# A change to a kernel

A Trainium2 kernel in raw Bass. Each change is traced through the code before it is run; then its result is given, and at the end why.

## The inputs

From the reference program:

~~~python
kernel_name = 'mk_adj_ffn_d1_adj_r2_2e9622'
_drawn_inputs = setup_inputs
def setup_inputs(seed: int=0):
    np.random.seed(seed)
    _w = jnp.asarray
    def _rec_inputs():
        import jax
        import jax.numpy as jnp
        _gk = jax.random.key(seed)
        x = -0.0005207 + 1.001 * jax.random.normal(jax.random.fold_in(_gk, 1), (64, 128, 128), jnp.float32)
        _w = (1.0 + jnp.arange(128, dtype=jnp.float32)) ** (-0.5)
        _w = _w / _w.mean()
        _pij = jnp.clip(0.0625 * _w[:, None] * _w[None, :], 0.0, 1.0)
        _a = jax.random.uniform(jax.random.fold_in(_gk, 2), (64, 128, 128)) < _pij
        adj = _a.astype(jnp.int32)
        return (x, adj)
    x, adj = _rec_inputs()
    def _L0_gnn_setup():
        import jax, jax.numpy as jnp
        import numpy as np
        ALPHA = 0.2
        NEG_INF = -9000000000000000.0
        key = jax.random.key(seed)
        k_h, k_adj, k_W, k_a = jax.random.split(key, 4)
        B, N, Din, Dout = (8, 512, 128, 128)
        h = jax.random.normal(k_h, (B, N, Din), dtype=jnp.float32)
        adj = jax.random.randint(k_adj, (B, N, N), 0, 2, dtype=jnp.int32)
        W = jax.random.normal(k_W, (Dout, Din), dtype=jnp.float32) * (1.0 / np.sqrt(Din))
        lim = np.float32(1.414 * np.sqrt(6.0 / (2 * Dout + 1)))
        a = jax.random.uniform(k_a, (2 * Dout, 1), dtype=jnp.float32, minval=-lim, maxval=lim)
        return {'h': h, 'adj': adj, 'W': W, 'a': a}
    _L0_gnn_all = _L0_gnn_setup()
    _L0_gnn_in = {k: v for k, v in _L0_gnn_all.items() if k in ('W', 'a')}
    del _L0_gnn_all
    def _L0_ffn_setup():
        import jax, jax.numpy as jnp
        import numpy as np
        D_MODEL = 128
        N_EXPERTS = 16
        HIDDEN = 256
        SCALE = 0.02
        key = jax.random.key(seed)
        ks = jax.random.split(key, 5)
        x = jax.random.normal(ks[0], (4, 4096, D_MODEL), dtype=jnp.float32)
        gate_w = jax.random.normal(ks[1], (D_MODEL, N_EXPERTS), dtype=jnp.float32) * SCALE
        gate_b = jnp.zeros((N_EXPERTS,), dtype=jnp.float32)
        w1 = jax.random.normal(ks[2], (N_EXPERTS, D_MODEL, HIDDEN), dtype=jnp.float32) * SCALE
        w2 = jax.random.normal(ks[3], (N_EXPERTS, D_MODEL, HIDDEN), dtype=jnp.float32) * SCALE
        w3 = jax.random.normal(ks[4], (N_EXPERTS, HIDDEN, D_MODEL), dtype=jnp.float32) * SCALE
        return {'x': x, 'gate_w': gate_w, 'gate_b': gate_b, 'w1': w1, 'w2': w2, 'w3': w3}
    _L0_ffn_all = _L0_ffn_setup()
    _L0_ffn_in = {k: v for k, v in _L0_ffn_all.items() if k in ('gate_w', 'gate_b', 'w1', 'w2', 'w3')}
    del _L0_ffn_all
    return {'x': x, 'adj': adj, 'L0_gnn_W': _L0_gnn_in['W'], 'L0_gnn_a': _L0_gnn_in['a'], 'L0_ffn_gate_w': _L0_ffn_in['gate_w'], 'L0_ffn_gate_b': _L0_ffn_in['gate_b'], 'L0_ffn_w1': _L0_ffn_in['w1'], 'L0_ffn_w2': _L0_ffn_in['w2'], 'L0_ffn_w3': _L0_ffn_in['w3']}
def setup_inputs(seed=0):
    import zlib
    import numpy as np
    out = dict(_drawn_inputs(seed))
    spreads = {'L0_ffn_gate_b': (0.0, 0.8)}
    factors = {'L0_ffn_gate_w': 8.0, 'L0_ffn_w1': 8.0, 'L0_ffn_w2': 8.0, 'L0_ffn_w3': 8.0}
    for name, (base, spread) in spreads.items():
        noise = np.random.default_rng([zlib.crc32(name.encode()), seed]).standard_normal(out[name].shape)
        drawn = base * np.exp(spread * noise) if base else spread * noise
        out[name] = jnp.asarray(drawn.astype(out[name].dtype))
    for name, factor in factors.items():
        out[name] = (out[name] * factor).astype(out[name].dtype)
    return out
~~~

## The kernel

This version passes the check below. Parts that the changes do not touch are left out, as marked.

~~~python
import concourse.bass as bass
from concourse import mybir
from contextlib import ExitStack
F32 = mybir.dt.float32
BF16 = mybir.dt.bfloat16
I32 = mybir.dt.int32
U32 = mybir.dt.uint32
ALU = mybir.AluOpType
ACT = mybir.ActivationFunctionType
AX = mybir.AxisListType
def gat_moe_kernel(nc: bass.Bass, x, adj, gnn_w, gnn_a, gate_w, gate_b, w1, w2, w3, out):
    NG, N, D = x.shape
    P = 128
    assert N == P and D == P
    GG = 4
    NI = NG // GG
    NE = gate_w.shape[1]
# ... lines 18 to 21 left out
    QT = 4
    SIZES = (3, 3, 2, 3, 2, 3)
    BG = max(SIZES)
    BT = BG * GG
    NB = len(SIZES)
    assert sum(SIZES) == NI
    EARLY = 3
    WARM = 12
    FIRST = [sum(SIZES[:b]) for b in range(NB + 1)]
    NL = 2
    NTA = (FIRST[EARLY] * GG - NE) // QT * QT
    NT = -(-(NG + NE - 1) // QT) * QT
# ... lines 34 to 42 stand in the diff
    ZBLK = NE * RBLK
    XROWS = (ZBLK + 1) * P
    NOWHERE = 2 * XROWS
    xs = [nc.dram_tensor(f"sorted_rows{c}", (XROWS, DW), F32, kind="Internal").ap() for c in range(NL)]
    ctx = ExitStack()
    with ctx:
        def sb(name, shape, dt=F32):
            return ctx.enter_context(nc.sbuf_tensor(name, shape, dt))
        def sem(name):
            return ctx.enter_context(nc.semaphore(name))
        R = sb("R", [P, NG, DW])
        W12 = sb("W12", [P, NE * 2 * HID])
        W3 = sb("W3", [P, NE * HC * D])
        LG = sb("LG", [P, NG, NE])
        ROW = sb("ROW", [P, NG], U32)
        EID = sb("EID", [1, NL * NT + 2 * QT], I32)
        BLK = sb("BLK", [1, NL * NT], I32)
        PADS = sb("PADS", [1, NL * NE], I32)
        ident = sb("ident", [P, P])
        before = sb("before", [P, P])
        before_bf = sb("before_bf", [P, P], BF16)
        rest_bf = sb("rest_bf", [P, P], BF16)
        ones_bf = sb("ones_bf", [P, P], BF16)
        barred = sb("barred", [P, P], BF16)
        e_before = sb("e_before", [P, NE, NE])
        e_rank = sb("e_rank", [P, NE])
# ... lines 69 to 76 stand in the diff
        pad = sb("pad", [P, DW])
        Wg = sb("Wg", [P, D])
        a12 = sb("a12", [P, 2])
        a12b = sb("a12b", [P, 2, P])
# ... lines 81 to 94 left out
        h = sb("h", [P, 2, GG * D])
        hT = sb("hT", [P, 2, GG * N])
        em = sb("em", [P, GG * N])
        neg_max = sb("neg_max", [P, 2, GG])
        row_sum = sb("row_sum", [P, 2, GG])
        row_inv = sb("row_inv", [P, GG])
# ... lines 101 to 109 stand in the diff
        r_l2 = sb("r_l2", [P, TE])
        oh = sb("oh", [P, BT, NL, NE], BF16)
# ... lines 112 to 127 stand in the diff
        hidT = prob[:].rearrange("p a (k m) -> p (a k) m", m=HC * P)
        bank = [ctx.enter_context(nc.psum_tensor(f"bank{i}", [P, 512], F32)) for i in range(8)]
        loaded = [sem(f"loaded{i}") for i in range(2)]
        small_in = sem("small_in")
        weights_in = sem("weights_in")
        consts = sem("consts")
        const_steps = sem("const_steps")
        setup_v = sem("setup_v")
        setup_p = sem("setup_p")
        bn1, bn2, ag1, ag2 = sem("bn1"), sem("bn2"), sem("ag1"), sem("ag2")
        var1_ready, rstd1_ready = sem("var1_ready"), sem("rstd1_ready")
        var2_ready, rstd2_ready = sem("var2_ready"), sem("rstd2_ready")
        h_ready, h_turned, hT_ready = sem("h_ready"), sem("h_turned"), sem("hT_ready")
        e_done, wh_done, wh_ready = sem("e_done"), sem("wh_done"), sem("wh_ready")
        mask_ready, em_ready, lr_ready = sem("mask_ready"), sem("em_ready"), sem("lr_ready")
        max_ready, exp_done = sem("max_ready"), sem("exp_done")
        prob_turned, probT_ready, att_done = sem("prob_turned"), sem("probT_ready"), sem("att_done")
        inv_ready, x2_ready, shift_ready = sem("inv_ready"), sem("x2_ready"), sem("shift_ready")
        h2_ready, h2_turned, h2T_ready = sem("h2_ready"), sem("h2_turned"), sem("h2T_ready")
        logits_done, logits_ready = sem("logits_done"), sem("logits_ready")
        a_steps, b_steps, t_steps = sem("a_steps"), sem("b_steps"), sem("t_steps")
        r_diff, r_exp = sem("r_diff"), sem("r_exp")
        r_chosen, r_pos, r_read, r_fixed = sem("r_chosen"), sem("r_pos"), sem("r_read"), sem("r_fixed")
        rows_ready = sem("rows_ready")
        pads_ready, cols_ready, cols_turned, table_ready = sem("pads_ready"), sem("cols_ready"), sem("cols_turned"), sem("table_ready")
        dump_set = sem("dump_set")
# ... lines 154 to 159 stand in the diff
        w_in = [[sem(f"w_in{par}{k}") for k in range(2)] for par in range(2)]
        w_copied = sem("w_copied")
        sent = [sem(f"sent{i}") for i in range(RB)]
        block = ctx.enter_context(nc.Block())
        def later(n, least):
            return not isinstance(n, int) or n >= least
        def phases(iteration, choose, place, settle, beside):
            for i in range(NI + 4):
                steps = {k: 0 <= i - k < NI for k in range(-1, 5)}
                chosen = [b for b in range(NB) if i == FIRST[b + 1] + 4]
                iteration(i, i % 2, lambda k: steps[k], chosen=chosen[0] if chosen else None)
                beside(i)
                for b in range(NB - 1):
                    if i == FIRST[b + 1] + 4:
                        place(b)
                    if i == FIRST[b + 1] + 5:
                        settle(b)
                    if i == FIRST[b + 1] + 3:
                        choose(b)
            choose(NB - 1)
        def values(engine, table, first, n, most):
            _, got = nc.values_load_multi_w_load_instructions(
                table[0:1, bass.ds(first, n)], engines=(engine,), min_val=0, max_val=most,
                skip_runtime_bounds_check_because="counted over the experts and their rows")
            return list(got)
        def experts(engine, q):
            return values(engine, EID, q * QT, QT, NE - 1)
        def out_bank(c, at, k):
# ... lines 188 to 202 stand in the diff
        @block.sync
        def _(sp):
            def load_group(i, par):
                if later(i, 2):
                    sp.wait_ge(mask_ready, i - 1)
                    sp.wait_ge(bn1, i - 1)
                sp.dma_start(R[:, bass.ds(i * GG, GG), D:2 * D], x_v[:, bass.ds(i * GG, GG), :]).then_inc(loaded[par], 16)
                sp.dma_start(adj_t[:, par, :].rearrange("p (g m) -> p g m", g=GG),
                             adj_v[:, bass.ds(i * GG, GG), :]).then_inc(loaded[par], 16)
            w12 = W12[:].rearrange("p (e k h) -> p e k h", e=NE, k=2)
            def load_expert(e):
                for k, w in enumerate((w1, w2)):
                    sp.dma_start(w12[:, bass.ds(e, 1), k, :],
                                 w[bass.ds(e, 1), :, :].rearrange("e d h -> d e h")).then_inc(weights_in, 16)
                sp.dma_start(W3[:, bass.ds(e * (HC * D), HC * D)].rearrange("p (c o) -> p c o", c=HC),
                             w3[bass.ds(e, 1), :, :].rearrange("e (c p) o -> p (e c) o", p=P)).then_inc(weights_in, 16)
            load_group(0, 0)
            sp.dma_start(Wg[:], gnn_w).then_inc(small_in, 16)
            for k in range(2):
                sp.dma_start(a12[:, k:k + 1], gnn_a[k * D:(k + 1) * D, :]).then_inc(small_in, 16)
            sp.dma_start(gw[:], gate_w).then_inc(small_in, 16)
            sp.dma_start(gb[:], gate_b.rearrange("(o e) -> o e", o=1).broadcast_to([P, NE])).then_inc(small_in, 16)
            load_group(1, 1)
            with sp.Fori(0, (NI - 2) // 2) as r:
# ... lines 227 to 231 left out
                load_expert(e)
            sp.wait_ge(consts, 2)
            for c in range(NL):
# ... lines 235 to 244 stand in the diff
                        sp.wait_ge(up_done, q * QT + k - (2 * QT - 1))
                    sp.dma_start(w_t[:, par, k, :], W12[:, bass.ds(e * (2 * HID), 2 * HID)]).then_inc(w_in[par][k], 16)
# ... lines 247 to 264 stand in the diff
            sp.wait_ge(pads_ready, 1)
            for b in range(NE // QT):
                clear_pads(0, b * QT, pad_in[0])
            load_up(3, 1)
            for b in range(NE // QT):
                clear_pads(1, b * QT, pad_in[1])
            sp.wait_ge(table_ready, 2)
# ... lines 272 to 298 stand in the diff
            pe.wait_ge(const_steps, 7)
            for _ in range(WARM):
                nc.tensor.matmul(RT[:], ones_bf[:], ones_bf[:, 0:1].broadcast_to([P, GG * N]), start=True, stop=True)
# ... lines 302 to 304 left out
            nc.tensor.transpose(TH2[:, 0:P], Wg[:], ident[:])
            nc.tensor.matmul(TH2[:, P:2 * P], Wg[:], a12b[:, 0, :], start=True, stop=True)
            nc.tensor.matmul(TH2[:, 2 * P:3 * P], Wg[:], a12b[:, 1, :], start=True, stop=True).then_inc(setup_p, 1)
            Z = RT[:, 0:BT * NL * NE].rearrange("p (t c e) -> p t c e", c=NL, e=NE)
            def turn(dst, src, last):
                for g in range(GG):
                    ins = nc.tensor.transpose(dst[:, g * P:(g + 1) * P], src(g), ident[:])
                ins.then_inc(last, 1)
            def iteration(i, par, has=lambda k: True, chosen=None):
                if has(2):
                    j = i - 2
                    if later(j, 1):
# ... lines 317 to 384 left out
            def settle(b):
# ... lines 386 to 388 left out
                for t in range(1, nt):
                    n = min(t, keep)
                    nc.tensor.matmul(Z[:, 0:n], ones_bf[:], oh[:, t:t + 1].broadcast_to([P, n, NL, NE]),
# ... lines 392 to 394 left out
            def turn_table(l, into=RT):
                pe.wait_ge(cols_ready, l + 1)
                for m in range(2):
                    at, n = TABLE_AT[l][m], TABLE_N[l]
                    ins = nc.tensor.matmul(into[:, at:at + n], t_col[:, l, m:m + 1].broadcast_to([P, P]),
                                           ident[:, 0:n], start=(l > 0), stop=True, skip_group_check=True)
                ins.then_inc(cols_turned, 1)
            def beside(i):
                if i == FIRST[EARLY] + 6:
                    turn_table(0)
            phases(iteration, choose, place, settle, beside)
            XP, H, O = bank[0], bank[1:5], bank[5:5 + NO]
            pe.wait_ge(weights_in, 48 * NE)
# ... lines 408 to 417 stand in the diff
                    pe.wait_ge(w_in[par][k], (q - par) * 8 + (c * (NQ // 2) + 1) * 16)
                else:
                    pe.wait_ge(w_copied, qa * 2 + (k - 1))
                if k == 0:
                    pe.wait_ge(xT_ready, qa + 1)
                if c or later(q, 1):
# ... lines 424 to 428 left out
            def down(c, q, at, k, e):
                t = q * QT + (c * NT + k)
                o = O[out_bank(c, at, k)]
# ... lines 432 to 445 stand in the diff
                        e_last = experts(mybir.EngineType.PE, q + (c * NQ - 1))[QT - LAG:]
# ... lines 447 to 466 stand in the diff
            def iteration(i, par, has=lambda k: True, chosen=None):
                if has(2):
                    j = i - 2
                    act.wait_ge(prob_turned, j + 1)
                    if later(j, 1):
                        act.wait_ge(att_done, j)
                    nc.scalar.activation(probT[:], TP[:], ACT.Copy).then_inc(probT_ready, 1)
                if has(3):
                    k = i - 3
                    act.wait_ge(shift_ready, k + 1)
                    for g in range(GG):
                        row = R[:, bass.ds(k * GG + g, 1), :].rearrange("p a d -> p (a d)")
                        ins = nc.scalar.activation(row[:, 0:D], row[:, D:2 * D], ACT.Identity,
# ... lines 480 to 482 left out
                if chosen is not None:
                    exp_of(chosen)
                if has(0):
# ... lines 486 to 489 left out
                    act.wait_ge(loaded[par], 32 * (i // 2) + 32 if isinstance(i, int) else (i - par) * 16 + 32)
# ... lines 491 to 517 left out
            def exp_of(b):
                nt = SIZES[b] * GG
                act.wait_ge(r_diff, b + 1)
                nc.scalar.activation(r_e[:, 1, 0:nt], r_e[:, 0, 0:nt], ACT.Exp).then_inc(r_exp, 1)
# ... lines 522 to 531 left out
            XP, H = bank[0], bank[1:5]
            def copy_rows(c, q, par):
                qa = q + c * NQ
                act.wait_ge(xs_turned, qa + 1)
                if c or later(q, 2):
                    act.wait_ge(up_done, (qa - 1) * QT)
                nc.scalar.activation(xT[:, par, :], XP[:], ACT.Copy).then_inc(xT_ready, 1)
            def silu(t, k):
                act.wait_ge(up_done, t + 1)
                if later(t, QT):
                    act.wait_ge(hid_ready, t - (QT - 1))
                nc.scalar.activation(sil[:, k, :], H[k][:, 0:HC * P], ACT.Silu).then_inc(silu_ready, 1)
            def copy_up(k, par, e):
                nc.scalar.activation(w_t[:, par, k, :], W12[:, bass.ds(e * (2 * HID), 2 * HID)], ACT.Copy).then_inc(w_copied, 1)
            def up_experts(q):
                return values(mybir.EngineType.Activation, EID, q * QT + 2, 2, NE - 1)
            act.wait_ge(weights_in, 48 * NE)
            act.wait_ge(table_ready, 1)
# ... lines 550 to 576 stand in the diff
            V = nc.vector
            def carry():
                dve.wait_ge(const_steps, 18)
            def row(i, g):
                return R[:, bass.ds(i * GG + g, 1), D:2 * D].rearrange("p a d -> p (a d)")
# ... lines 582 to 588 left out
            def normalize(i, dst, col, batch_par):
                for g in range(GG):
                    ins = V.tensor_scalar(dst(g), row(i, g), mv[:, batch_par, col + g, 0:1],
                                          rstd[:, batch_par, col + g:col + g + 1], ALU.subtract, ALU.mult)
                return ins
            def add_eps(i, batch_par, col, ag, var):
                dve.wait_ge(ag, (i + 1) * GG)
                V.tensor_scalar(var_eps[:, batch_par, col:col + GG], mv[:, batch_par, col:col + GG, 1], EPS, None, ALU.add)\
                    .then_inc(var, 1)
            def first_stats(i, par):
                dve.wait_ge(loaded[par], 32 * (i // 2) + 32 if isinstance(i, int) else (i - par) * 16 + 32)
                return i
            def iteration(i, par, has=lambda k: True, chosen=None):
                if has(0):
# ... lines 603 to 605 left out
                    normalize(i, lambda g: h[:, par, g * D:(g + 1) * D], 0, 1 - par).then_inc(h_ready, 1)
                if has(1):
# ... lines 608 to 610 left out
                    V.scalar_tensor_tensor(lr[:, 1 - par, :], E[:], (1 + SLOPE) / 2, em[:], ALU.mult, ALU.add).then_inc(lr_ready, 1)
                if has(3):
                    dve.wait_ge(rstd2_ready, i - 2)
                    V.scalar_tensor_tensor(shift[:, 1 - par, :], mv[:, 1 - par, GG:2 * GG, 0], -1.0,
                                           rstd[:, 1 - par, GG:2 * GG], ALU.mult, ALU.mult).then_inc(shift_ready, 1)
# ... lines 616 to 669 left out
            def choose(b):
                link = chain(a_steps, b * A_STEPS)
                first, nt = FIRST[b] * GG, SIZES[b] * GG
                r_a, r_b, r_c = r_ab[:, 0:nt * NE], r_ab[:, TE:TE + nt * NE], r_l2[:, 0:nt * NE]
                dve.wait_ge(logits_ready, FIRST[b + 1])
# ... lines 675 to 687 left out
                V.tensor_tensor(r_e[:, 0, 0:nt], r_m[:, 1, 0:nt], r_m[:, 0, 0:nt], ALU.subtract).then_inc(r_diff, 1)
            def place(b):
                link = chain(b_steps, b * B_STEPS)
                first, nt = FIRST[b] * GG, SIZES[b] * GG
                tiles = bass.ds(first, nt)
                gate = [R[:, tiles, GATE + c:GATE + c + 1].rearrange("p t o -> p (t o)") for c in range(NL)]
                dve.wait_ge(r_exp, b + 1)
                link(V.tensor_scalar(r_e[:, 2, 0:nt], r_e[:, 1, 0:nt], 1.0, None, ALU.add))
                link(V.reciprocal(gate[0], r_e[:, 2, 0:nt]))
                V.tensor_tensor(gate[1], r_e[:, 1, 0:nt], gate[0], ALU.mult)
                dve.wait_ge(r_pos, b + 1)
                at = r_ab[:, 0:nt * NL * NE].rearrange("p (t c e) -> p t c e", c=NL, e=NE)
                V.tensor_tensor(at, oh[:, 0:nt], RT[:, 0:nt * NL * NE].rearrange("p (t c e) -> p t c e", c=NL, e=NE), ALU.mult)\
                    .then_inc(r_read, 1)
                dve.wait_ge(r_read, b + 1)
                link(V.tensor_reduce(r_row[:, 0:nt], at, AX.X, ALU.add))
                V.tensor_copy(ROW[:, tiles], r_row[:, 0:nt, 0])
                V.tensor_copy(R[:, tiles, ROW2].bitcast(U32), r_row[:, 0:nt, 1]).then_inc(rows_ready, 1)
            def settle(b):
                pass
            step = chain(t_steps, 0)
            def scaled(counts, offset, n):
                step(V.scalar_tensor_tensor(t_n[:, 0, 0:n], counts, 1.0 / P, offset, ALU.mult, ALU.subtract))
# ... lines 711 to 771 stand in the diff
            aggregate(1, 0, ag1)
            add_eps(0, 1, 0, ag1, var1_ready)
            dve.wait_ge(small_in, 80)
            for k in range(2):
                ins = V.tensor_copy(a12b[:, k, :], a12[:, k:k + 1].broadcast_to([P, P]))
# ... lines 777 to 779 left out
            place(NB - 1)
            count_rows()
            H, O = bank[1:5], bank[5:5 + NO]
            def gate_hidden(t, k):
                dve.wait_ge(silu_ready, t + 1)
# ... lines 785 to 796 stand in the diff
                def quad(q, at, nth, first=False, last=False):
                    t = q * QT + c * NT
# ... lines 799 to 814 stand in the diff
            g.memset(pad[:], 0.0).then_inc(consts, 1)
            g.memset(h2T[:, BT * NL * NE:GG * N], 0.0)
            g.iota(h2T[:, 0:BT * NL * NE].rearrange("p (t e) -> p t e", e=NE), pattern=[[0, BT * NL], [RBLK * P, NE]], base=0, channel_multiplier=0,
                   allow_small_or_imprecise_dtypes=True).then_inc(const_steps, 1)
            g.memset(half_neg[:], -0.5).then_inc(const_steps, 1)
            g.memset(ident[:], 0.0).then_inc(const_steps, 1)
# ... lines 821 to 824 left out
            g.affine_select(out=ident[:], in_=ident[:], compare_op=ALU.not_equal, fill=1.0, base=0,
# ... lines 826 to 832 left out
            g.tensor_scalar(rest_bf[:], before[:], -1.0, 1.0, ALU.mult, ALU.add).then_inc(const_steps, 1)
            g.tensor_scalar(barred[:], ident[:], -MASKED, None, ALU.mult).then_inc(const_steps, 1)
            g.iota(R[:, :, DEST].bitcast(I32), pattern=[[P, NG]], base=0, channel_multiplier=1)
            pool.wait_ge(consts, 1)
            g.iota(pad[:, ROW2:DEST + 1].bitcast(I32), pattern=[[0, 2]], base=NOWHERE, channel_multiplier=1).then_inc(consts, 1)
            g.iota(e_rank[:], pattern=[[-1, NE]], base=NE, channel_multiplier=0, allow_small_or_imprecise_dtypes=True).then_inc(const_steps, 1)
            g.iota(t_n[:, 0, :].rearrange("p (c e) -> p c e", e=NE), pattern=[[0, NL], [RBLK, NE]], base=0, channel_multiplier=0,
                   allow_small_or_imprecise_dtypes=True).then_inc(const_steps, 1)
# ... lines 841 to 848 stand in the diff
                pool.wait_ge(var, i + 1)
                if i >= 2:
                    pool.wait_ge(read, i - 1)
                g.tensor_tensor(rstd[:, par, col:col + GG], var_eps[:, par, col:col + GG], half_neg[:], ALU.pow).then_inc(rstd_done, 1)
            def dispatch(t):
                if t % GG == 0 and t // GG in FIRST:
                    pool.wait_ge(rows_ready, FIRST.index(t // GG) + 1)
                if t == FIRST[EARLY] * GG:
                    for q in range(NQA):
                        pool.wait_ge(xs_in[q], 16 * QT)
                pool.indirect_dma_start(xs[0], bass.IndirectOffsetOnAxis(ap=ROW[:, t:t + 1], axis=0),
                                        R[:, t, :], None).then_inc(dispatched_a if t < FIRST[EARLY] * GG else dispatched_b, 16)
# ... lines 861 to 871 left out
            for m in range(t, NG):
                if m - t in PACED:
                    pool.wait_ge(up_done, PACED[m - t])
# ... lines 875 to 887 stand in the diff
_OUTS = [((64, 128, 128), 'float32')]
def kernel(**inputs):
    import numpy as _np
# ... lines 891 to 905 left out
~~~

## The check

Each version is built for the chip and then run in the instruction-level simulator with its race detector on. The run must end, and the outputs must be finite and agree with the reference within bounds. A version can fail by a data race, a semaphore race, a deadlock, NaN or inf, wrong values, a read of memory that it has not written, or a refusal by the build. The simulator fills memory that was never written with NaN and refuses most reads of bytes that still belong to an earlier tile.

## Change 1, to the kernel above

~~~diff
--- before.py
+++ after.py
@@ -34,9 +34,12 @@
     NQA = NTA // QT
     NQ = NT // QT
     RB = 6
+    NQX = 3
     LAG, NO = 3, 3
     assert (NQ - 2) % RB == 0 and RB % 2 == 0 and NQA == RB - 2
+    NQH = -(-(FIRST[EARLY] * GG + NE) // QT)
     assert FIRST[EARLY] * GG >= RB * QT
+    assert NQH == 2 * RB and (RB + NQX + NQA) * QT <= NG
     ROW2, DEST, GATE = 2 * D, 2 * D + 1, 2 * D + 2
     DW = GATE + NL
     RBLK = NG + 1
@@ -69,8 +72,10 @@
         e_up = sb("e_up", [P, NL * NE])
         e_down = sb("e_down", [P, NL * NE])
         e_jump = sb("e_jump", [P, NE])
-        b_jump = sb("b_jump", [P, NE])
-        b_no = sb("b_no", [P, 1])
+        e_base = sb("e_base", [P, NL * NE])
+        b_jump = sb("b_jump", [P, 2 * NE])
+        s_jump = sb("s_jump", [P, NE])
+        b_no = sb("b_no", [P, NL])
         warm = sb("warm", [P, 1])
         tile_no = sb("tile_no", [P, 1])
         half_neg = sb("half_neg", [P, GG])
@@ -101,9 +106,9 @@
         prob = sb("prob", [P, 2, GG * N])
         probT = sb("probT", [P, GG * N])
         h2T = sb("h2T", [P, GG * N])
-        TABLE_N = (32, 64, 96)
-        TABLE_AT = ((384, 448), (128, 192), (256, 352))
-        TABLE_FIRST = (0, NTA, NT)
+        TABLE_N = (32, 64, 32, 96)
+        TABLE_AT = ((384, 448), (128, 192), (128, 192), (128, 224))
+        TABLE_FIRST = (0, NTA, NT, NT + NTA)
         TE = BT * NE
         r_m = sb("r_m", [P, 4, BT])
         r_ab = sb("r_ab", [P, 2 * TE])
@@ -112,16 +117,17 @@
         r_e = sb("r_e", [P, 3, BT])
         r_row = sb("r_row", [P, BT, NL])
         t_n = sb("t_n", [P, 3, NL * NE])
-        t_f = sb("t_f", [P, 3, NE])
+        t_full = sb("t_full", [P, NL, NE])
+        t_ceil = sb("t_ceil", [P, NL, NE])
         t_cut = sb("t_cut", [P, 2, NE])
-        t_used = sb("t_used", [P, NE])
-        t_step = sb("t_step", [P, NE])
-        t_left = sb("t_left", [P, NE])
+        t_used = sb("t_used", [P, NL, NE])
+        t_half = sb("t_half", [P, NE])
+        t_start = sb("t_start", [P, 2, NE])
+        t_left = sb("t_left", [P, 2, NE])
         t_ee = sb("t_ee", [P, NE, NE])
-        t_s = sb("t_s", [P, 3, 5, NE])
-        t_b = sb("t_b", [P, 3])
-        t_col = sb("t_col", [P, 3, 2])
-        rows = R[:, 0:RB * QT, :]
+        t_s = sb("t_s", [P, 4, 5, 2 * NE])
+        t_b = sb("t_b", [P, 4])
+        t_col = sb("t_col", [P, 4, 2])
         xT = sb("xT", [P, 2, QT * P])
         sil = hT[:].rearrange("p a (k m) -> p (a k) m", m=HC * P)
         w_t = sb("w_t", [P, 2, QT, 2 * HID])
@@ -154,6 +160,7 @@
         dispatched_a, dispatched_b = sem("dispatched_a"), sem("dispatched_b")
         pad_in = [sem(f"pad_in{c}") for c in range(NL)]
         xs_in = [sem(f"xs_in{i}") for i in range(RB)]
+        ahead_in, ahead_sent = sem("ahead_in"), sem("ahead_sent")
         xs_turned, xT_ready = sem("xs_turned"), sem("xT_ready")
         up_done, silu_ready, hid_ready = sem("up_done"), sem("silu_ready"), sem("hid_ready")
         down_done, row_ready = sem("down_done"), sem("row_ready")
@@ -188,15 +195,31 @@
             return (at % RB * QT + k + c * NT) % NO
         def uses(slot):
             return len(range(slot, NQ, RB))
-        def list_run(eng, quad, peel=False):
-            quad(0, 0, 0, first=True)
-            if peel:
-                for q in range(1, RB + 1):
-                    quad(q, q, 0)
-            with eng.Fori(1 if peel else 0, (NQ - 2) // RB) as r:
-                for at in range(1, RB + 1):
-                    quad(r * RB + at, at, r)
-            quad(NQ - 1, 1, (NQ - 2) // RB, last=True)
+        def sends(slot):
+            return 2 * uses(slot) - (1 if slot < NQA else 0)
+        def first_row(c, q, at):
+            if isinstance(q, int) and c == 0 and q >= NQ - NQX:
+                return (RB + q - (NQ - NQX)) * QT
+            if isinstance(q, int) and c == 1 and q < NQA:
+                return (RB + NQX + q) * QT
+            return at % RB * QT
+        def before_it(c, q, at):
+            if c == 1 and isinstance(q, int) and q == 0:
+                return 0, NQ - 1, 1
+            return c, q - 1, at + RB - 1
+        def behind_it(c, q, at, nth):
+            if c == 0 and q == NQ - 1:
+                return 1, 0, 0, 0
+            return c, q + 1, (at + 1) % RB, nth + (at + 1) // RB
+        def list_run(eng, quad, c):
+            quad(0, 0, 0, first=(c == 0))
+            for q in range(1, NQ - 1 if c == 0 else RB + 1):
+                quad(q, (q - 1) % RB + 1, (q - 1) // RB)
+            if c == 1:
+                with eng.Fori(1, (NQ - 2) // RB) as r:
+                    for at in range(1, RB + 1):
+                        quad(r * RB + at, at, r)
+            quad(NQ - 1, 1, (NQ - 2) // RB, last=(c == 1))
         x_v = x.rearrange("g n d -> n g d")
         adj_v = adj.rearrange("g n m -> n g m")
         out_rows = out.rearrange("g n d -> (g n) d")
@@ -235,10 +258,11 @@
                 sp.dma_start(xs[c][ZBLK * P:(ZBLK + 1) * P, :], pad[:]).then_inc(dump_set, 16)
             def load_quad(c, q, slot, nth):
                 blocks = values(mybir.EngineType.SP, BLK, q * QT + c * NT, QT, ZBLK)
-                if later(nth, 1):
-                    sp.wait_ge(sent[slot], (nth + c * uses(slot)) * (16 * QT))
+                at = first_row(c, q, slot)
+                if later(nth, 1) and at < RB * QT:
+                    sp.wait_ge(sent[slot], nth * (16 * QT) if c == 0 else (nth + (sends(slot) - uses(slot))) * (16 * QT))
                 for k in range(QT):
-                    sp.dma_start(rows[:, slot * QT + k, :], xs[c][bass.ds(blocks[k] * P, P), :]).then_inc(xs_in[slot], 16)
+                    sp.dma_start(R[:, at + k, :], xs[c][bass.ds(blocks[k] * P, P), :]).then_inc(xs_in[slot], 16)
             def load_up(q, par):
                 for k, e in enumerate(values(mybir.EngineType.SP, EID, q * QT, 2, NE - 1)):
                     if later(q, 2):
@@ -247,18 +271,22 @@
             def clear_pads(c, first, signal):
                 for at in values(mybir.EngineType.SP, PADS, c * NE + first, QT, (NE * RBLK - 1) * P):
                     sp.dma_start(xs[c][bass.ds(at, P), :], pad[:]).then_inc(signal, 16)
-            def looped_loads(c):
-                with sp.Fori(1, (NQ - 2) // RB) as r:
-                    for b in range(RB):
-                        load_quad(c, r * RB + (b + 2), (b + 2) % RB, r + (b + 2) // RB)
-                        load_up(r * RB + (c * NQ + b + 2), b % 2)
+            def load_ahead():
+                sp.wait_ge(table_ready, 3)
+                blocks = [values(mybir.EngineType.SP, BLK, q * QT + NT, QT, ZBLK) for q in range(NQA)]
+                for slot in range(RB):
+                    sp.wait_ge(sent[slot], NQH // RB * 16 * QT)
+                sp.wait_ge(pad_in[1], 16 * NE)
+                for q in range(NQA):
+                    for k in range(QT):
+                        sp.dma_start(R[:, first_row(1, q, q) + k, :], xs[1][bass.ds(blocks[q][k] * P, P), :]).then_inc(ahead_in, 16)
             sp.wait_ge(weights_in, 48 * NE)
             sp.wait_ge(table_ready, 1)
             early = [values(mybir.EngineType.SP, BLK, q * QT, QT, ZBLK) for q in range(NQA)]
             sp.wait_ge(dispatched_a, 16 * GG * FIRST[EARLY])
             for q in range(NQA):
                 for k in range(QT):
-                    sp.dma_start(rows[:, q * QT + k, :], xs[0][bass.ds(early[q][k] * P, P), :]).then_inc(xs_in[q], 16)
+                    sp.dma_start(R[:, q * QT + k, :], xs[0][bass.ds(early[q][k] * P, P), :]).then_inc(xs_in[q], 16)
             for q in range(2):
                 load_up(q, q)
             load_up(2, 0)
@@ -272,27 +300,32 @@
             sp.wait_ge(dispatched_b, 16 * (NG - GG * FIRST[EARLY]))
             sp.wait_ge(dump_set, 16 * NL)
             sp.wait_ge(pad_in[0], 16 * NE)
-            for q in range(NQA, RB):
-                load_quad(0, q, q, 0)
+            for q in range(NQA, NQH + NQA):
+                load_quad(0, q, q % RB, q // RB)
                 load_up(q, q % 2)
-            for q in (RB, RB + 1):
-                load_quad(0, q, q - RB, 1)
+            for q in (NQH + NQA, NQH + NQA + 1):
+                load_quad(0, q, q % RB, q // RB)
+            load_ahead()
+            for q in range(NQH + NQA, NQ):
+                if q >= NQH + NQA + 2:
+                    load_quad(0, q, q % RB, q // RB)
                 load_up(q, q % 2)
-            looped_loads(0)
-            sp.wait_ge(table_ready, 3)
-            for q in (NQ, NQ + 1):
+            sp.wait_ge(table_ready, 4)
+            for q in range(NQ, NQ + NQA - 1):
                 load_up(q, q % 2)
-            sp.wait_ge(pad_in[1], 16 * NE)
             for slot in range(RB):
                 sp.wait_ge(sent[slot], 16 * QT * uses(slot))
-            for q in range(2):
-                load_quad(1, q, q, 0)
-            for n in range(RB):
-                load_quad(1, n + 2, (n + 2) % RB, (n + 2) // RB)
-                load_up(NQ + n + 2, n % 2)
-            looped_loads(1)
+            for q in range(NQA, RB + 2):
+                load_quad(1, q, q % RB, q // RB)
+                load_up(NQ + q - 1, (q - 1) % 2)
+            with sp.Fori(1, (NQ - 2) // RB) as r:
+                for b in range(RB):
+                    load_quad(1, r * RB + (b + 2), (b + 2) % RB, r + (b + 2) // RB)
+                    load_up(r * RB + (NQ + b + 1), (b + 1) % 2)
+            load_up(2 * NQ - 1, 1)
             for slot in range(RB):
-                sp.wait_ge(sent[slot], 2 * 16 * QT * uses(slot))
+                sp.wait_ge(sent[slot], 16 * QT * sends(slot))
+            sp.wait_ge(ahead_sent, 16 * NTA)
         @block.tensor
         def _(pe):
             TH, TP, TH2, E, WH, HP, LO, RT = bank
@@ -408,10 +441,15 @@
             pe.wait_ge(table_ready, 1)
             def turn_rows(c, q, slot, nth):
                 qa = q + c * NQ
-                pe.wait_ge(xs_in[slot], (nth + c * uses(slot) + 1) * (16 * QT))
+                at = first_row(c, q, slot)
+                if c == 1 and isinstance(q, int) and q < NQA:
+                    pe.wait_ge(ahead_in, 16 * NTA)
+                else:
+                    loads = nth + 1 if c == 0 else nth + (sends(slot) - uses(slot) + 1)
+                    pe.wait_ge(xs_in[slot], loads * (16 * QT))
                 if c or later(q, 1):
                     pe.wait_ge(xT_ready, qa)
-                turn(XP, lambda k: rows[:, slot * QT + k, 0:D], xs_turned)
+                turn(XP, lambda k: R[:, at + k, 0:D], xs_turned)
             def up(c, q, par, k):
                 qa = q + c * NQ
                 if k < 2:
@@ -432,14 +470,14 @@
                 pe.wait_ge(hid_ready, t + 1)
                 if c or later(q, 1) or k >= NO:
                     pe.wait_ge(row_ready, t - (NO - 1))
-                if c == 0 and isinstance(q, int) and q in (1, 2) and k == 0:
+                if c == 0 and q in (1, 2, 3) and k == 0:
                     turn_table(q, o)
                 for m in range(HC):
                     ins = nc.tensor.matmul(o[:, 0:D], hidT[:, k, m * P:(m + 1) * P],
                                            W3[:, bass.ds(e * (HC * D) + m * D, D)], start=(m == 0), stop=(m == HC - 1))
                 ins.then_inc(down_done, 1)
+            turn_rows(0, 0, 0, 0)
             for c in range(NL):
-                turn_rows(c, 0, 0, 0)
                 def quad(q, at, nth, first=False, last=False):
                     par = at % 2
                     if not first:
@@ -447,20 +485,20 @@
                     e = experts(mybir.EngineType.PE, q + c * NQ)
                     for k in range(QT):
                         up(c, q, par, k)
-                        if first and c == 0 and k == 1:
+                        if first and k == 1:
                             count(NB - 1)
-                        if first and c == 0 and k == 2:
+                        if first and k == 2:
                             settle(NB - 1)
                         if k == 0 and not last:
-                            turn_rows(c, q + 1, (at + 1) % RB, nth + (at + 1) // RB)
+                            turn_rows(*behind_it(c, q, at, nth))
                         if k >= LAG:
                             down(c, q, at, k - LAG, e[k - LAG])
                         elif not first:
-                            down(c, q - 1, at + RB - 1, k + (QT - LAG), e_last[k])
+                            down(*before_it(c, q, at), k + (QT - LAG), e_last[k])
                     if last:
                         for k in range(QT - LAG, QT):
                             down(c, q, at, k, e[k])
-                list_run(pe, quad, peel=(c == 0))
+                list_run(pe, quad, c)
         @block.scalar
         def _(act):
             TH, TP, TH2, E, WH, HP, LO, RT = bank
@@ -550,27 +588,26 @@
             for q in range(2):
                 for k, e in zip((2, 3), up_experts(q)):
                     copy_up(k, q, e)
+            copy_rows(0, 0, 0)
+            exp_of(NB - 1)
+            nc.scalar.activation(warm[:], ident[:, 0:1], ACT.Silu)
             for c in range(NL):
-                copy_rows(c, 0, 0)
-                if c == 0:
-                    exp_of(NB - 1)
-                    nc.scalar.activation(warm[:], ident[:, 0:1], ACT.Silu)
                 def quad(q, at, nth, first=False, last=False):
                     par = at % 2
-                    ahead = not (last and c == NL - 1)
+                    ahead = not last
                     for k in range(QT):
                         silu(q * QT + (c * NT + k), k)
                         if k == 0 and not last:
-                            copy_rows(c, q + 1, 1 - par)
+                            copy_rows(*behind_it(c, q, at, nth)[0:2], 1 - par)
                         if k == 1 and ahead:
-                            if c == 0 and at == NQA - 2:
+                            if c == 0 and q == NQA - 2:
                                 act.wait_ge(table_ready, 2)
-                            if c == 0 and at == RB:
-                                act.wait_ge(table_ready, 3)
+                            if c == 0 and q == RB:
+                                act.wait_ge(table_ready, 4)
                             e = up_experts(q + (c * NQ + 2))
                         if k >= 2 and ahead:
                             copy_up(k, par, e[k - 2])
-                list_run(act, quad)
+                list_run(act, quad, c)
         @block.vector
         def _(dve):
             TH, TP, TH2, E, WH, HP, LO, RT = bank
@@ -711,61 +748,85 @@
             def rounded(dst, n):
                 step(V.tensor_scalar(t_n[:, 1, 0:n], t_n[:, 0, 0:n], float(2 ** 23), None, ALU.add))
                 return step(V.tensor_scalar(dst, t_n[:, 1, 0:n], float(2 ** 23), 0.0, ALU.subtract, ALU.max))
-            def spread(l, n):
+            def spread(l, n, part=0):
+                e = slice(part * NE, (part + 1) * NE)
                 step(V.tensor_tensor(t_ee[:], e_before[:], per_expert(n, NE), ALU.mult))
-                step(V.tensor_reduce(t_s[:, l, 0, :], t_ee[:], AX.X, ALU.add))
-                step(V.tensor_tensor(t_s[:, l, 1, :], t_s[:, l, 0, :], n, ALU.add))
-            def passed(l, n, jump):
-                step(V.tensor_tensor(t_s[:, l, 2, :], t_s[:, l, 1, :], tile_no[:].broadcast_to([P, NE]), ALU.is_le))
-                step(V.tensor_tensor(t_s[:, l, 3, :], jump[:], n, ALU.subtract))
-                step(V.tensor_tensor(t_s[:, l, 4, :], t_s[:, l, 2, :], t_s[:, l, 3, :], ALU.mult))
-            def columns(l, origin):
-                step(V.tensor_reduce(t_b[:, l:l + 1], t_s[:, l, 4, :], AX.X, ALU.add))
-                step(V.tensor_reduce(t_col[:, l, 0:1], t_s[:, l, 2, 0:NE - 1], AX.X, ALU.add))
-                V.tensor_scalar(t_col[:, l, 1:2], t_b[:, l:l + 1], origin[:], float(ZBLK), ALU.add, ALU.min).then_inc(cols_ready, 1)
+                step(V.tensor_reduce(t_s[:, l, 0, e], t_ee[:], AX.X, ALU.add))
+                step(V.tensor_tensor(t_s[:, l, 1, e], t_s[:, l, 0, e], n, ALU.add))
+                if part:
+                    step(V.tensor_scalar(t_s[:, l, 0:2, e], t_s[:, l, 0:2, e], t_s[:, l, 1, NE - 1:NE], None, ALU.add))
+            def passed(l, n, jump, w):
+                step(V.tensor_tensor(t_s[:, l, 2, 0:w], t_s[:, l, 1, 0:w], tile_no[:].broadcast_to([P, w]), ALU.is_le))
+                step(V.tensor_tensor(t_s[:, l, 3, 0:w], jump, n, ALU.subtract))
+                step(V.tensor_tensor(t_s[:, l, 4, 0:w], t_s[:, l, 2, 0:w], t_s[:, l, 3, 0:w], ALU.mult))
+            def columns(l, origin, w):
+                step(V.tensor_reduce(t_b[:, l:l + 1], t_s[:, l, 4, 0:w], AX.X, ALU.add))
+                step(V.tensor_reduce(t_col[:, l, 0:1], t_s[:, l, 2, 0:w - 1], AX.X, ALU.add))
+                if w > NE:
+                    step(V.scalar_tensor_tensor(t_col[:, l, 0:1], t_s[:, l, 2, NE - 1:NE], -float(NE), t_col[:, l, 0:1],
+                                                ALU.mult, ALU.add))
+                V.tensor_scalar(t_col[:, l, 1:2], t_b[:, l:l + 1], origin, float(ZBLK), ALU.add, ALU.min).then_inc(cols_ready, 1)
+            def used(c, l):
+                step(V.tensor_scalar(t_cut[:], t_s[:, l, 0:2, 0:NE], float(NTA), None, ALU.min))
+                step(V.tensor_tensor(t_used[:, c, :], t_cut[:, 1, :], t_cut[:, 0, :], ALU.subtract))
             def read_table(l, source=RT):
-                first, n = TABLE_FIRST[l], (NTA, NT - NTA, NT)[l]
-                ahead = n + 2 * QT if l == 2 else n
+                first, n = TABLE_FIRST[l], (NTA, NT - NTA)[l % 2]
+                ahead = n + 2 * QT if l == 3 else n
                 dve.wait_ge(cols_turned, l + 1)
                 V.tensor_copy(EID[0:1, first:first + ahead], source[0:1, TABLE_AT[l][0]:TABLE_AT[l][0] + ahead])
                 V.tensor_copy(BLK[0:1, first:first + n], source[0:1, TABLE_AT[l][1]:TABLE_AT[l][1] + n]).then_inc(table_ready, 1)
-            full, ceil = t_f[:, 0, :], t_f[:, 1:3, :].rearrange("p c e -> p (c e)")
+            def flat(ap):
+                return ap.rearrange("p c e -> p (c e)")
             def beside(i):
                 if i == FIRST[EARLY] + 5:
                     dve.wait_ge(r_fixed, EARLY)
-                    scaled(RT[:, 0:NE], e_down[:, 0:NE], NE)
-                    rounded(full, NE)
-                    spread(0, full)
-                    passed(0, full, e_jump)
-                    columns(0, tile_no)
+                    scaled(RT[:, 0:NL * NE], e_down[:], NL * NE)
+                    rounded(flat(t_full[:]), NL * NE)
+                    spread(0, t_full[:, 0, :])
+                    passed(0, t_full[:, 0, :], e_jump[:], NE)
+                    columns(0, tile_no[:], NE)
                 if i == FIRST[EARLY] + 6:
                     read_table(0)
                 if i == NI + 2:
-                    step(V.tensor_scalar(t_cut[:], t_s[:, 0, 0:2, :], float(NTA), None, ALU.min))
-                    step(V.tensor_tensor(t_used[:], t_cut[:, 1, :], t_cut[:, 0, :], ALU.subtract))
-                    step(V.tensor_tensor(t_step[:, 0:NE - 1], t_used[:, 1:NE], t_used[:, 0:NE - 1], ALU.subtract))
-                    step(V.tensor_scalar(b_jump[:, 0:NE - 1], t_step[:, 0:NE - 1], float(RBLK), None, ALU.add))
-                    step(V.tensor_tensor(b_no[:], tile_no[:], t_used[:, 0:1], ALU.add))
+                    used(0, 0)
             def count_rows():
                 dve.wait_ge(r_fixed, NB)
                 V.tensor_copy(PADS[:], RT[0:1, 0:NL * NE]).then_inc(pads_ready, 1)
                 scaled(RT[:, 0:NL * NE], e_up[:], NL * NE)
-                rounded(ceil, NL * NE)
-            left, second = t_left[:], t_f[:, 2, :]
+                rounded(flat(t_ceil[:]), NL * NE)
             def aside(q, k):
                 if q == 0 and k == 0:
-                    step(V.tensor_tensor(left, t_f[:, 1, :], t_used[:], ALU.subtract))
-                    spread(1, left)
+                    step(V.scalar_tensor_tensor(t_half[:], t_full[:, 0, :], 1.0, t_ceil[:, 0, :], ALU.add, ALU.min))
+                    step(V.tensor_tensor(t_left[:, 0, :], t_half[:], t_used[:, 0, :], ALU.subtract))
+                    step(V.tensor_tensor(t_left[:, 1, :], t_ceil[:, 0, :], t_half[:], ALU.subtract))
+                    for part in range(2):
+                        spread(1, t_left[:, part, :], part)
                 if q == 0 and k == 1:
-                    passed(1, left, b_jump)
+                    step(V.tensor_tensor(t_start[:, 0, :], e_base[:, 0:NE], t_used[:, 0, :], ALU.add))
+                    step(V.tensor_tensor(t_start[:, 1, :], e_base[:, 0:NE], t_half[:], ALU.add))
+                    start = flat(t_start[:])
+                    step(V.tensor_tensor(b_jump[:, 0:2 * NE - 1], start[:, 1:2 * NE], start[:, 0:2 * NE - 1], ALU.subtract))
+                    passed(1, flat(t_left[:]), b_jump[:], 2 * NE)
                 if q == 0 and k == 2:
-                    columns(1, b_no)
+                    step(V.tensor_tensor(b_no[:, 0:1], tile_no[:], t_used[:, 0, 0:1], ALU.add))
+                    columns(1, b_no[:, 0:1], 2 * NE)
                 if q == 1 and k == 0:
-                    spread(2, second)
+                    spread(2, t_full[:, 1, :])
                 if q == 1 and k == 1:
-                    passed(2, second, e_jump)
+                    passed(2, t_full[:, 1, :], e_jump[:], NE)
                 if q == 1 and k == 2:
-                    columns(2, tile_no)
+                    columns(2, tile_no[:], NE)
+                if q == 2 and k == 0:
+                    used(1, 2)
+                    step(V.tensor_tensor(t_left[:, 0, :], t_ceil[:, 1, :], t_used[:, 1, :], ALU.subtract))
+                    spread(3, t_left[:, 0, :])
+                if q == 2 and k == 1:
+                    step(V.tensor_tensor(t_start[:, 0, :], e_base[:, 0:NE], t_used[:, 1, :], ALU.add))
+                    step(V.tensor_tensor(s_jump[:, 0:NE - 1], t_start[:, 0, 1:NE], t_start[:, 0, 0:NE - 1], ALU.subtract))
+                    passed(3, t_left[:, 0, :], s_jump[:], NE)
+                if q == 2 and k == 2:
+                    step(V.tensor_tensor(b_no[:, 1:2], tile_no[:], t_used[:, 1, 0:1], ALU.add))
+                    columns(3, b_no[:, 1:2], NE)
             first_stats(0, 0)
             stats_of(0, 1, 0, bn1)
             dve.wait_ge(bn1, 1)
@@ -785,12 +846,12 @@
                 if later(t, QT):
                     dve.wait_ge(down_done, t - (QT - 1))
                 V.tensor_tensor(hidT[:, k, :], sil[:, k, :], H[k][:, HC * P:2 * HC * P], ALU.mult).then_inc(hid_ready, 1)
-            def add_row(c, t, at, k, table=None):
+            def add_row(c, q, at, t, k, table=None):
                 dve.wait_ge(down_done, t + 1)
                 o = O[out_bank(c, at, k)]
                 if table is not None:
                     read_table(table, o)
-                r = rows[:, at % RB * QT + k, :]
+                r = R[:, first_row(c, q, at) + k, :]
                 V.scalar_tensor_tensor(r[:, D:2 * D], o[:, 0:D], r[:, GATE + c:GATE + c + 1], r[:, D:2 * D],
                                        ALU.mult, ALU.add).then_inc(row_ready, 1)
             for c in range(NL):
@@ -799,16 +860,16 @@
                     for k in range(QT):
                         gate_hidden(t + k, k)
                         if k >= LAG:
-                            add_row(c, t + (k - LAG), at, k - LAG,
-                                    table=q if c == 0 and isinstance(q, int) and q in (1, 2) and k == LAG else None)
+                            add_row(c, q, at, t + (k - LAG), k - LAG,
+                                    table=q if c == 0 and q in (1, 2, 3) and k == LAG else None)
                         elif not first:
-                            add_row(c, t + (k - LAG), at + RB - 1, k + (QT - LAG))
-                        if c == 0 and isinstance(q, int):
+                            add_row(*before_it(c, q, at), t + (k - LAG), k + (QT - LAG))
+                        if c == 0:
                             aside(q, k)
                     if last:
                         for k in range(QT - LAG, QT):
-                            add_row(c, t + k, at, k)
-                list_run(dve, quad, peel=(c == 0))
+                            add_row(c, q, at, t + k, k)
+                list_run(dve, quad, c)
         @block.gpsimd
         def _(pool):
             g = nc.gpsimd
@@ -841,8 +902,10 @@
             g.iota(tile_no[:], pattern=[[1, 1]], base=0, channel_multiplier=1, allow_small_or_imprecise_dtypes=True).then_inc(const_steps, 1)
             g.memset(e_jump[:, 0:NE - 1], float(RBLK))
             g.memset(b_jump[:], float(2 * ZBLK))
+            g.memset(s_jump[:], float(2 * ZBLK))
             g.memset(e_jump[:, NE - 1:NE], float(2 * ZBLK)).then_inc(const_steps, 1)
             pool.wait_ge(const_steps, 16)
+            g.tensor_copy(e_base[:], t_n[:, 0, :])
             g.tensor_scalar(e_up[:], t_n[:, 0, :], -0.498, None, ALU.add).then_inc(const_steps, 1)
             g.tensor_scalar(e_down[:], t_n[:, 0, :], 0.498, None, ALU.add).then_inc(const_steps, 1)
             def root(var, rstd_done, i, par, col, read):
@@ -875,13 +938,16 @@
                 dispatch(m)
             def send(c, q, slot, k):
                 pool.wait_ge(row_ready, q * QT + (c * NT + k + 1))
-                r = rows[:, slot * QT + k, :]
+                r = R[:, first_row(c, q, slot) + k, :]
                 to, source, most = (xs[1], r, XROWS - 1) if c == 0 else (out_rows, r[:, D:2 * D], NG * P - 1)
                 at = ROW2 if c == 0 else DEST
                 pool.indirect_dma_start(to, bass.IndirectOffsetOnAxis(ap=r[:, at:at + 1].bitcast(U32), axis=0), source, None,
-                                        bounds_check=most, oob_is_err=False).then_inc(sent[slot], 16)
+                                        bounds_check=most, oob_is_err=False)\
+                    .then_inc(ahead_sent if c == 1 and q < NQA else sent[slot], 16)
             for c in range(NL):
                 for q in range(NQ):
+                    if c == 0 and q == NQH:
+                        pool.wait_ge(ahead_in, 16 * NTA)
                     for k in range(QT):
                         send(c, q, q % RB, k)
 _INS = ['x', 'adj', 'L0_gnn_W', 'L0_gnn_a', 'L0_ffn_gate_w', 'L0_ffn_gate_b', 'L0_ffn_w1', 'L0_ffn_w2', 'L0_ffn_w3']
~~~

### Trace

**Step 1. Hunks in order.**
- Constants: NQX, NQH and one assert with two conditions.
- Buffers: e_base, s_jump, b_jump 2*NE wide, b_no NL wide. TABLE_* gets four entries. t_f splits into t_full/t_ceil; t_half and t_start are new; t_s is [4,5,2*NE]; `rows` goes.
- Semaphores ahead_in, ahead_sent.
- sends, first_row, before_it, behind_it; list_run unrolls list 0.
- SP: load_quad placement and waits, load_ahead, new load order.
- PE: turn_rows, turn_table for q 1..3, joined lists.
- ACT: joined lists, table waits.
- DVE: four tables, aside, add_row.
- Pool: s_jump, e_base, send, wait on ahead_in.

**Step 2. Constants.** FIRST = 0,3,6,8,11,13,16. NTA = 16, NT = 80, NQA = 4, NQ = 20, NQH = ceil(48/4) = 12 = 2*RB. The new assert's second condition gives (6+3+4)*4 = 52 <= 64. All asserts hold.

**Step 3. Row places.** List 0 uses R tiles 0..23, then q 17,18,19 at 24,28,32 (through 35). List 1 q 0..3 take 36..51, and later quads return to 0..23. Could a load hit a tile still waiting for dispatch? `sp.wait_ge(dispatched_b, ...)` precedes quad 4 and everything after, and the early loads in tiles 0..15 follow dispatched_a. Tiles 24..51 are filled once each, so no further guard is needed there.

**Step 4. Index helpers.** List 0: q=5 has at 5, nth 0 and is followed by slot 0, nth 1. q=6 (at 6, nth 0) gives slot 1, nth 1. q=18 (at 6, nth 2) gives slot 1, nth 3. q=19 gives (1,0,0,0). List 1 q=0 looks back to (0,19,1), row 32, bank (4+k)%3; t=77 has k=1 and 77%3 = 2 = 5%3. In the loop, q=7 looks back to q=6 with at 6, tile 0, where q=6 was loaded. The last quad looks back to 18, slot 0. PE and DVE agree.

**Step 5. xs_in counts.** uses = 4,4,3,3,3,3; sends = 7,7,5,5,6,6. List 1 q=4, slot 4: (0+3+1)*64, after three loads of list 0. q=6, slot 0: (1+3+1)*64 = 320, after four. q=8, slot 2: (1+2+1)*64, after three. q=18: 3+3+1 = 7 loads. All exact.
Quad 17 skips the sent wait; can its increments on xs_in[5] satisfy PE's wait of 128 for quad 11? SP first issues load_up(15), which waits up_done 53 and 54. Tile 53 lies in quad 13, so PE has passed the quad-11 wait. For 18 and 19 the same up_done 54 places PE beyond turn_rows of 12 and 13. Those increments cannot be mistaken.

**Step 6. sent and ahead_sent.** Quads 12..16 wait 128, two sends per slot. load_ahead waits 128 on all six slots; can a send of quad 12 or later supply part of it? Pool stops at `if c == 0 and q == NQH` until ahead_in reaches 256, and that needs load_ahead to have issued. List 1 q=6 waits (1+3)*64 = 256, list 0's four sends; slot 4 nth 1 waits 256 = three plus q=4. Quads 0..3 signal ahead_sent, 16*16 = 256. The final waits cover 64*sends and ahead_sent.

**Step 7. Does Pool's stop deadlock?** Before load_ahead, SP needs sent from quads up to 10 and up_done 54. PE needs row_ready from DVE, not sends, and quads 12 and 13 are already loaded with weights. load_ahead needs sends through quad 11, before Pool's stop. Table 3 (count) comes at DVE q=2. The chain moves on, then load_up(16) and the rest follow. load_up(22) wants up_done 82, in list 1 quad 0, whose rows come from ahead_in and need no later SP load.

**Step 8. Weight loads.** List 1: 20,21,22, then 23..26, loop r=1,2 gives 27..38, then 39. Parities are 1 for 23 and 27 (b=0). Every quad is loaded once and in order, so `w_in` counts match.

**Step 9. Is the ahead data complete?** Table 2 lists whole blocks made by the first 32 tiles' rows. The sum of 16 floors of counts totalling 32 blocks exceeds 16, so 16 entries exist. Those tokens must be sent by list 0's first 48 tiles. t_half = min(full+1, ceil) covers every early row, and its sum is <= 48. Table 0 holds 16 of these and part 0 of table 1 the rest, ahead of part 1. Reads of xs[1] follow all sent >= 128 and pad_in[1] complete; later scatters wait for ahead_in. As the DMA page of the Trainium skill requires, the completion semaphore rather than queue position gives that order.

**Step 10. Table 1 arithmetic.** The segment ends of part 1 gain part 0's total through t_s[:,l,1,15:16]. That scalar lies outside the written columns 16..31. Block = used[0] + j + sum(jump - n) over passed segments, which telescopes to start_s + (j - segment start), including the negative jump 15->16. Element 31 of b_jump stays 2080, so a tile beyond the list clips at ZBLK. Expert = passed count minus 16 once end 15 has passed: range 0..15. The operands are fp32 in SBUF, with pointer scalars [P,1].

**Step 11. Tables 2 and 3.** used(1,2) reads t_s[:,2,0:2], made at q=1 and not altered. s_jump[15] is 2080. EID 96+72 = 168 is its exact size; BLK 96+64 = 160. Table 3 occupies columns 128..223 and 224..319 of a bank, clear of o[:,0:128]. Its matmuls set start, clearing bits but not data (the PSUM page), and the following down starts afresh. ACT's q=18 reads EID 162 and 163, inside the extra entries. columns(3) at DVE q=2,k=2 precedes PE's demand at q=3.

**Step 12. Reused temporaries and first writers.** t_left, t_start and t_cut are rewritten through `step`, the same chain that read them. t_full[:,1] is written from RT[:,16:32] by the widened scaled. count_rows reads the same 32 columns, and Z's first tile spans both lists; the matmul that fills them is partly left out. e_base reads t_n after const_steps 16 and precedes e_up/e_down, whose increments make 18, the value `carry` waits. Each Q7 core processes its instructions in order, so completion of e_down covers e_base and the s_jump memset. DVE's overwrite of t_n comes later.

**Step 13. Engine handovers.** turn_rows(1,0) waits xT_ready 20; copy_rows(1,0,0) waits xs_turned 21 and up_done 76, already met by silu(76). ACT waits table 2 at q=2 before EID 18, and table 4 at q=6. PE reads EID for q=4 after row_ready waits beyond t=4, whose DVE add follows the table copy. `first` is true only in list 0, so count and settle run once.

**Step 14. Space.** Growth is near 2 KiB and two semaphores; the full sum cannot be formed. SP holds 16 block values in load_ahead, as `early` does; register limits are not printed.

**Step 15. Weighing.** No fault was found. The riskiest new access is reading xs[1] while list 0 still scatters into it; it is closed by `sp.wait_ge(sent[slot], NQH // RB * 16 * QT)` and Pool's `pool.wait_ge(ahead_in, 16 * NTA)`. The remaining doubt lies in left-out lines and registers. The forecast is a pass.

Verdict before the run: it passes the check (chance of passing: 85 in 100).

### Result

The version passed the check. It also gave the right result on a Trainium2 chip.

## Why change 1 passed

A near version failed with a semaphore race:

~~~text
SemaphoreRace: Pool (I-12023) increments semaphore 176:sent0 from 256 to 272 and is not ordered after SP (I-1801)'s wait for it >= 256, which can be met by Pool (I-11895) (incremented it to 144), Pool (I-11899) (incremented it to 160), Pool (I-11903) (incremented it to 176), Pool (I-11907) (incremented it to 192), Pool (I-11991) (incremented it to 208), Pool (I-11995) (incremented it to 224), Pool (I-11999) (incremented it to 240), Pool (I-12003) (incremented it to 256) and also by Pool (I-11899) (incremented it to 160), Pool (I-11903) (incremented it to 176), Pool (I-11907) (incremented it to 192), Pool (I-11991) (incremented it to 208), Pool (I-11995) (incremented it to 224), Pool (I-11999 [cut]
~~~

From that version to this one (the hunks that bear on the fault; one other is left out):

~~~diff
--- before.py
+++ after.py
@@ -161,5 +161,5 @@
         pad_in = [sem(f"pad_in{c}") for c in range(NL)]
         xs_in = [sem(f"xs_in{i}") for i in range(RB)]
-        ahead_in = sem("ahead_in")
+        ahead_in, ahead_sent = sem("ahead_in"), sem("ahead_sent")
         xs_turned, xT_ready = sem("xs_turned"), sem("xT_ready")
         up_done, silu_ready, hid_ready = sem("up_done"), sem("silu_ready"), sem("hid_ready")
@@ -196,4 +196,6 @@
         def uses(slot):
             return len(range(slot, NQ, RB))
+        def sends(slot):
+            return 2 * uses(slot) - (1 if slot < NQA else 0)
         def first_row(c, q, at):
             if isinstance(q, int) and c == 0 and q >= NQ - NQX:
@@ -259,5 +261,5 @@
                 at = first_row(c, q, slot)
                 if later(nth, 1) and at < RB * QT:
-                    sp.wait_ge(sent[slot], (nth + c * uses(slot)) * (16 * QT))
+                    sp.wait_ge(sent[slot], nth * (16 * QT) if c == 0 else (nth + (sends(slot) - uses(slot))) * (16 * QT))
                 for k in range(QT):
                     sp.dma_start(R[:, at + k, :], xs[c][bass.ds(blocks[k] * P, P), :]).then_inc(xs_in[slot], 16)
@@ -323,5 +325,6 @@
             load_up(2 * NQ - 1, 1)
             for slot in range(RB):
-                sp.wait_ge(sent[slot], 2 * 16 * QT * uses(slot))
+                sp.wait_ge(sent[slot], 16 * QT * sends(slot))
+            sp.wait_ge(ahead_sent, 16 * NTA)
         @block.tensor
         def _(pe):
@@ -940,5 +943,6 @@
                 at = ROW2 if c == 0 else DEST
                 pool.indirect_dma_start(to, bass.IndirectOffsetOnAxis(ap=r[:, at:at + 1].bitcast(U32), axis=0), source, None,
-                                        bounds_check=most, oob_is_err=False).then_inc(sent[slot], 16)
+                                        bounds_check=most, oob_is_err=False)\
+                    .then_inc(ahead_sent if c == 1 and q < NQA else sent[slot], 16)
             for c in range(NL):
                 for q in range(NQ):
~~~

The fragile place is SP's wait between the lists, `sp.wait_ge(sent[slot], 16 * QT * uses(slot))`. For slot 0 it is 4*64 = 256: the sends of list 0's quads 0, 6, 12 and 18. Only then may SP load later list 1 quads from `xs[1]`.

List 1's quads 0 to 3 take their rows from `load_ahead`, issued before this wait, and the loop over `range(NQ, NQ + NQA - 1)` loads weights for quads 0 to 2 before it too, so nothing holds the sends of quads 0 and 1 and the first send of quad 2 behind it; quad 3's weights are loaded only after it. In the near version the sends of all four ended in `.then_inc(sent[slot], 16)`. Pool I-12023, 256 to 272, is list 1 quad 0's first send, because list 0 gives `sent[0]` exactly sixteen increments of 16. SP I-1801 is this wait: among slot 0's waits in the near code only it has the value 256, since quad 18 skips its wait and list 1's start at 320.

The message states the rule: the wait could be met by one set of increments or by another that leaves out I-11895. A list 0 scatter could then still be unfinished.

`.then_inc(ahead_sent if c == 1 and q < NQA else sent[slot], 16)` moves those sends away. The next `sent[0]` increment is list 1 quad 6's, whose rows SP loads after the wait. `sends` recounts to 7, 7, 5, 5, 6, 6, and `ahead_sent` gets its own final wait of 256. Wrong data on a chip: not run.

The trace in hindsight. The forecast was right. Step 6 came nearest: it counted list 1 quad 6's wait as 256 and put quads 0 to 3 on `ahead_sent` with 16*16 = 256. Yet among the waits on `sent` it asked the two-sets question only of the 128 waits in `load_ahead`, not of the 256 wait between the lists, where the near version raced. Step 15 ranked the `xs[1]` reads made ahead as riskiest; that risk is real and closed by its two quoted lines, but the near run broke at the later reads' gate. Step 12's counts in RT rest partly on left-out lines, and step 14 left space and registers open. The result settles both for this program.

To carry over. When some rows are loaded before a wait that counts sends, check that their own sends do not increment the counted semaphore, unless they are ordered after the sends it counts. For each threshold, find the next increment and the line that orders it after the wait or after the increments that the wait counts.
